# A change to a kernel

A Trainium2 kernel in raw Bass. Each change is traced through the code before it is run; then its result is given, and at the end why.

## The inputs

The reference program's inputs, by name, type and shape:

~~~text
x: float32 [4096, 128]
adj: float32 [4096, 4096]
L0_gnn_kernel: float32 [128, 128]
L0_gnn_bias: float32 [128]
L0_gnn_beta: float32 [4096]
L1_gnn_W: float32 [128, 256]
L1_gnn_b: float32 [128]
L2_gnn_W: float32 [128, 128]
L2_gnn_b: float32 [128]
L2_gnn_gamma: float32 [128]
L2_gnn_beta: float32 [128]
L3_gnn_W_self: float32 [128, 128]
L3_gnn_W_neigh: float32 [128, 128]
~~~

## The kernel

This version passes the check below.

~~~python
from contextlib import ExitStack
import concourse.bass as bass
from concourse import mybir
NODES, FEATURES, LAYERS = 4096, 128, 4
P, QUADRANTS, QUAD = 128, 4, 32
CHUNK = 512
CHUNKS = NODES // CHUNK
GROUPS = CHUNK // QUAD
BLOCKS = NODES // P
BLOCK_SET = 4
PAIRS = BLOCKS // 2
SLABS = 2
WIDTH = NODES // SLABS // QUADRANTS
SLAB_PAIRS = PAIRS // SLABS
RAW_RING, TURNED_RING = 3, 8
FOLDS, FOLD_GROUPS = 4, 4
HALF = WIDTH // 2
PIECES = 4
DEGREE, CONCAT, BATCHNORM, SAGE = range(4)
SLAB_COUNT = LAYERS * CHUNKS * SLABS
LOAD = 16 * QUADRANTS
LOOPS = 16 * 9
CONSTANTS = 16 * 9
EPS = 1e-5
SLOPE = 0.2
WEIGHTS_AT, OWN_AT = 1, 12
EPILOGUE_AT = (10, 11, 12, 14)
def pair_blocks(k, n):
    t, i = divmod(n, SLAB_PAIRS)
    if k == 0 and t == 0:
        piece, two = divmod(i, 2)
        return t, [(P * piece + QUAD * s, BLOCK_SET * s + piece) for s in (2 * two, 2 * two + 1)]
    s, h = divmod(i, 2)
    return t, [(P * b + QUAD * s, BLOCK_SET * (BLOCK_SET * t + s) + b) for b in (2 * h, 2 * h + 1)]
def gnn_layers(nc, x, adj, w_degree, bias_degree, self_loop, w_concat, bias_concat, w_batch, bias_batch,
               gamma, shift_batch, w_self, w_neighbour, out):
    f32 = mybir.dt.float32
    ACT, ALU, AXIS = mybir.ActivationFunctionType, mybir.AluOpType, mybir.AxisListType
    adj_slabs = adj.rearrange("(a g s r) (t q f) -> a s t q r g f", a=SLABS, g=GROUPS, r=QUAD, t=SLABS, q=QUADRANTS)
    x_by_chunk = x.rearrange("(a q b s j) d -> a s q j b d", a=SLABS, q=QUADRANTS, b=BLOCK_SET, j=QUAD)
    out_by_chunk = out.rearrange("(a q b s j) d -> a s q j b d", a=SLABS, q=QUADRANTS, b=BLOCK_SET, j=QUAD)
    loops_by_slab = self_loop.rearrange("(a q b s j) -> a q s b j", a=SLABS, q=QUADRANTS, b=BLOCK_SET, j=QUAD)
    with ExitStack() as ctx:
        def sbuf(name, shape, dtype=f32):
            return ctx.enter_context(nc.sbuf_tensor(name, shape, dtype))
        def psum(name, shape):
            return ctx.enter_context(nc.psum_tensor(name, shape, f32))
        def sem(name):
            return ctx.enter_context(nc.semaphore(name))
        raw = sbuf("raw", [P, RAW_RING, GROUPS, WIDTH])
        turned = sbuf("turned", [P, TURNED_RING, 2, CHUNK])
        even = sbuf("even", [P, BLOCKS, FEATURES])
        odd = sbuf("odd", [P, BLOCKS, FEATURES])
        projected = sbuf("projected", [P, BLOCKS, FEATURES])
        folds = projected[:, :, :].rearrange("p (i a) d -> p i (a d)", i=FOLDS).rearrange(
            "p i (g f) -> p i g f", g=FOLD_GROUPS)
        products = odd[:, :, :].rearrange("p (c b) d -> p c (b d)", c=CHUNKS)
        agg_t = sbuf("agg_t", [P, CHUNK])
        own_t = sbuf("own_t", [P, CHUNK])
        output_t = sbuf("output_t", [P, CHUNK])
        new = sbuf("new", [P, 2, BLOCK_SET, FEATURES])
        biased = sbuf("biased", [P, BLOCK_SET, FEATURES])
        own_rows = sbuf("own_rows", [P, BLOCK_SET, FEATURES])
        diagonal = sbuf("diagonal", [P, BLOCK_SET, P])
        normed_t = sbuf("normed_t", [P, 2, CHUNK])
        w1 = normed_t[:, 0, 0:2 * FEATURES]
        loops_raw = normed_t[0:BLOCKS, 1, 0:P]
        stats = sbuf("stats", [P, 2, BLOCK_SET, 6])
        mean_var = sbuf("mean_var", [P, 2, BLOCK_SET, 2])
        var_eps = sbuf("var_eps", [P, 2, BLOCK_SET])
        std = sbuf("std", [P, 2, BLOCK_SET])
        rstd = sbuf("rstd", [P, 2, BLOCK_SET])
        newton = sbuf("newton", [P, 2, BLOCK_SET])
        minus_mean = sbuf("minus_mean", [P, 2, BLOCK_SET])
        row_parts = sbuf("row_parts", [P, 2, SLABS, GROUPS])
        row_degrees = sbuf("row_degrees", [P, BLOCK_SET])
        degree = sbuf("degree", [P, BLOCK_SET])
        clipped = sbuf("clipped", [P, BLOCK_SET])
        inv_looped = sbuf("inv_looped", [P, BLOCK_SET])
        inv_degree = sbuf("inv_degree", [P, BLOCKS])
        bn_stats = sbuf("bn_stats", [P, CHUNKS, 6])
        bn_mean_var = sbuf("bn_mean_var", [P, 2])
        bn_var_eps = sbuf("bn_var_eps", [P, 1])
        bn_std = sbuf("bn_std", [P, 1])
        bn_rstd = sbuf("bn_rstd", [P, 1])
        bn_newton = sbuf("bn_newton", [P, 1])
        bn_scale = sbuf("bn_scale", [P, 1])
        bn_mean = sbuf("bn_mean", [P, 1])
        bn_shift = sbuf("bn_shift", [P, 1])
        ident = sbuf("ident", [P, P])
        fold = sbuf("fold", [P, QUADRANTS, QUAD])
        loop_rows = sbuf("loop_rows", [P, BLOCKS])
        w0 = sbuf("w0", [P, FEATURES])
        w1_t = sbuf("w1_t", [P, 2, FEATURES])
        w2 = sbuf("w2", [P, FEATURES])
        w3_self = sbuf("w3_self", [P, FEATURES])
        w3_neighbour = sbuf("w3_neighbour", [P, FEATURES])
        bias0 = sbuf("bias0", [P, 1, FEATURES])
        bias1 = sbuf("bias1", [P, 1, FEATURES])
        bias2 = sbuf("bias2", [P, 1])
        gamma2 = sbuf("gamma2", [P, 1])
        beta2 = sbuf("beta2", [P, 1])
        agg = psum("agg", [P, 2, CHUNK])
        y = psum("y", [P, CHUNK])
        y_own = psum("y_own", [P, CHUNK])
        own_turned = psum("own_turned", [P, CHUNK])
        rows_turned = psum("rows_turned", [P, 2, CHUNK])
        sums = psum("sums", [P, CHUNK])
        y_rows = y[:, :].rearrange("p (b d) -> p b d", b=BLOCK_SET)
        y_own_rows = y_own[:, :].rearrange("p (b d) -> p b d", b=BLOCK_SET)
        def operand_of(layer):
            return (even, odd, projected, odd)[layer]
        def input_of(layer):
            return (even, odd, even, odd)[layer]
        def output_of(layer):
            return (odd, even, odd, even)[layer]
        def chunk_blocks(c):
            return slice(BLOCK_SET * c, BLOCK_SET * (c + 1))
        def lanes(q):
            return slice(QUAD * q, QUAD * (q + 1))
        def columns(b):
            return slice(P * b, P * (b + 1))
        piece_loaded = [sem(f"piece_loaded_{i}") for i in range(PIECES)]
        slab_loaded = [sem(f"slab_loaded_{i}") for i in range(RAW_RING)]
        x_loaded = [sem(f"x_loaded_{c}") for c in range(CHUNKS)]
        loops_loaded, constants_loaded = sem("loops_loaded"), sem("constants_loaded")
        stored = sem("stored")
        pair_turned, pair_used = sem("pair_turned"), sem("pair_used")
        ident_made, zeros_made = sem("ident_made"), sem("zeros_made")
        loops_turned, loops_placed = sem("loops_turned"), sem("loops_placed")
        w1_turned, w1_placed, self_made = sem("w1_turned"), sem("w1_placed"), sem("self_made")
        rows_folded, rows_summed = sem("rows_folded"), sem("rows_summed")
        diagonal_made, loops_added, biased_made = sem("diagonal_made"), sem("loops_added"), sem("biased_made")
        degree_done, degree_copied, inverse_ready = sem("degree_done"), sem("degree_copied"), sem("inverse_ready")
        agg_copied, y_done, y_read = sem("agg_copied"), sem("y_done"), sem("y_read")
        own_flipped, own_copied = sem("own_flipped"), sem("own_copied")
        own_done, own_rows_copied = sem("own_done"), sem("own_rows_copied")
        output_flipped, output_copied = sem("output_flipped"), sem("output_copied")
        projected_done, projected_copied = sem("projected_done"), sem("projected_copied")
        var_ready, std_ready, norm_ready, x_normed = sem("var_ready"), sem("std_ready"), sem("norm_ready"), sem("x_normed")
        product_counted, product_copied = sem("product_counted"), sem("product_copied")
        bn_var_ready, bn_std_ready, bn_ready = sem("bn_var_ready"), sem("bn_std_ready"), sem("bn_ready")
        scaled, leaky_done, rows_flipped, residual_read = sem("scaled"), sem("leaky_done"), sem("rows_flipped"), sem("residual_read")
        vector_step = sem("vector_step")
        block = ctx.enter_context(nc.Block())
        def y_count(layer, c):
            return CHUNKS * (layer - (layer == SAGE)) + c + 1
        def own_count(layer, c):
            return (0 if layer == CONCAT else CHUNKS) + c + 1
        def free_slab(engine, i):
            held = i - RAW_RING
            engine.wait_ge(pair_turned, SLAB_PAIRS * (held + 1))
            if held < CHUNKS * SLABS:
                engine.wait_ge(rows_folded, FOLDS * (held + 1))
        def load_slab(engine, i, quadrants):
            k, t = divmod(i, SLABS)
            a, s = divmod(k % CHUNKS, BLOCK_SET)
            for q in quadrants:
                engine.dma_start(raw[lanes(q), i % RAW_RING, :, :], adj_slabs[a, s, t, q],
                                 ).then_inc(slab_loaded[i % RAW_RING], 16)
        def wait_slab(engine, i):
            if i == 0:
                for piece in range(PIECES):
                    engine.wait_ge(piece_loaded[piece], LOAD)
            else:
                engine.wait_ge(slab_loaded[i % RAW_RING], LOAD * (i // RAW_RING + (i % RAW_RING > 0)))
        @block.sync
        def _(sp):
            def store(c):
                sp.wait_ge(x_normed, CHUNKS * SAGE + c + 1)
                a, s = divmod(c, BLOCK_SET)
                for q in range(QUADRANTS):
                    sp.dma_start(out_by_chunk[a, s, q], even[lanes(q), chunk_blocks(c), :]).then_inc(stored, 16)
            for piece in range(PIECES):
                for q in (0, 2, 1, 3):
                    sp.dma_start(raw[lanes(q), 0, :, columns(piece)], adj_slabs[0, 0, 0, q][:, :, columns(piece)],
                                 ).then_inc(piece_loaded[piece], 16)
            for i in range(1, SLAB_COUNT):
                if i >= RAW_RING:
                    free_slab(sp, i)
                load_slab(sp, i, (0, 1))
                if i % SLABS == 0 and i >= SLABS * (CHUNKS * SAGE + 3):
                    store(i // SLABS - CHUNKS * SAGE - 3)
            for c in range(CHUNKS - 3, CHUNKS):
                store(c)
            sp.wait_ge(stored, LOAD * CHUNKS)
        @block.gpsimd
        def _(pool):
            nc.gpsimd.memset(ident[:, :], 0.0).then_inc(zeros_made, 1)
            nc.gpsimd.memset(fold[:, :, :], 0.0).then_inc(zeros_made, 1)
            pool.wait_ge(zeros_made, 2)
            nc.gpsimd.affine_select(out=ident[:, :], in_=ident[:, :], compare_op=ALU.not_equal, fill=1.0,
                                    base=0, pattern=[[-1, P]], channel_multiplier=1).then_inc(ident_made, 1)
            pool.wait_ge(ident_made, 1)
            squares = ident[:, :].rearrange("p (q j) -> p q j", q=QUADRANTS)
            for q in range(QUADRANTS):
                nc.gpsimd.tensor_tensor(fold[:, :, :], fold[:, :, :],
                                        squares[:, q:q + 1, :].to_broadcast([P, QUADRANTS, QUAD]),
                                        ALU.add).then_inc(ident_made, 1)
                pool.wait_ge(ident_made, q + 2)
            def fold_slab(i):
                wait_slab(pool, i)
                for f in range(FOLDS):
                    n = FOLDS * i + f
                    if n >= FOLDS:
                        pool.wait_ge(rows_summed, n - FOLDS + 1)
                    groups = slice(FOLD_GROUPS * f, FOLD_GROUPS * (f + 1))
                    nc.gpsimd.tensor_tensor(folds[:, f], raw[:, i % RAW_RING, groups, 0:HALF],
                                            raw[:, i % RAW_RING, groups, HALF:WIDTH], ALU.add).then_inc(rows_folded, 1)
            def make_diagonal(c):
                if c == 0:
                    pool.wait_ge(loops_placed, 1)
                else:
                    pool.wait_ge(loops_added, c)
                for b in range(BLOCK_SET):
                    made = nc.gpsimd.tensor_scalar(diagonal[:, b, :], ident[:, :],
                                                   loop_rows[:, BLOCK_SET * c + b:BLOCK_SET * c + b + 1], None, ALU.mult)
                made.then_inc(diagonal_made, 1)
            def make_biased(c):
                pool.wait_ge(x_loaded[c], LOAD)
                if c == 0:
                    pool.wait_ge(constants_loaded, CONSTANTS)
                else:
                    pool.wait_ge(y_read, c)
                nc.gpsimd.tensor_tensor(biased[:, :, :], even[:, chunk_blocks(c), :],
                                        bias0[:, :, :].to_broadcast([P, BLOCK_SET, FEATURES]),
                                        ALU.add).then_inc(biased_made, 1)
            fold_slab(0)
            make_diagonal(0)
            make_biased(0)
            fold_slab(1)
            for c in range(1, CHUNKS):
                fold_slab(SLABS * c)
                make_diagonal(c)
                fold_slab(SLABS * c + 1)
                make_biased(c)
            nc.gpsimd.tensor_tensor(w3_self[:, :], w3_self[:, :], ident[:, :], ALU.add).then_inc(self_made, 1)
        @block.scalar
        def _(act):
            def load_x(c):
                a, s = divmod(c, BLOCK_SET)
                for q in range(QUADRANTS):
                    act.dma_start(even[lanes(q), chunk_blocks(c), :], x_by_chunk[a, s, q]).then_inc(x_loaded[c], 16)
            def load_loops():
                for a in range(SLABS):
                    for q in range(QUADRANTS):
                        act.dma_start(loops_raw[GROUPS * a:GROUPS * (a + 1), lanes(q)], loops_by_slab[a, q],
                                      ).then_inc(loops_loaded, 16)
                act.dma_start(w1, w_concat).then_inc(loops_loaded, 16)
            def load_constants():
                act.dma_start(w0[:, :], w_degree).then_inc(constants_loaded, 16)
                act.dma_start(w2[:, :], w_batch).then_inc(constants_loaded, 16)
                act.dma_start(w3_self[:, :], w_self).then_inc(constants_loaded, 16)
                act.dma_start(w3_neighbour[:, :], w_neighbour).then_inc(constants_loaded, 16)
                act.dma_start(bias0[:, 0, :], bias_degree.partition_broadcast(P)).then_inc(constants_loaded, 16)
                act.dma_start(bias1[:, 0, :], bias_concat.partition_broadcast(P)).then_inc(constants_loaded, 16)
                for to, a in ((bias2, bias_batch), (gamma2, gamma), (beta2, shift_batch)):
                    act.dma_start(to[:, :], a.rearrange("(p a) -> p a", a=1)).then_inc(constants_loaded, 16)
            def sum_rows(c, t):
                for f in range(FOLDS):
                    act.wait_ge(rows_folded, FOLDS * (SLABS * c + t) + f + 1)
                    if t == 0 and f == 0 and c >= 2:
                        act.wait_ge(degree_done, c - 1)
                    for g in range(FOLD_GROUPS):
                        at = FOLD_GROUPS * f + g
                        done = nc.scalar.activation(folds[:, f, g, :], folds[:, f, g, :], ACT.Copy,
                                                    accum_out=row_parts[:, c % 2, t, at:at + 1])
                    done.then_inc(rows_summed, 1)
            def copy_degrees(c):
                act.wait_ge(degree_done, c + 1)
                if c > 0:
                    act.wait_ge(inverse_ready, 2 * c)
                for q in range(QUADRANTS):
                    done = nc.scalar.activation(row_degrees[lanes(q), :],
                                                sums[lanes(q), BLOCK_SET * q:BLOCK_SET * (q + 1)], ACT.Copy)
                done.then_inc(degree_copied, 1)
            def copy_agg(layer, c):
                e = CHUNKS * layer + c
                act.wait_ge(pair_used, PAIRS * (e + 1))
                if layer == BATCHNORM:
                    act.wait_ge(product_counted, c + 1)
                    nc.scalar.activation(products[:, c, :].rearrange("p (b q j) -> p b q j", b=BLOCK_SET, q=QUADRANTS),
                                         agg[:, e % 2, :].rearrange("p (q b j) -> p b q j", q=QUADRANTS, b=BLOCK_SET),
                                         ACT.Copy).then_inc(product_copied, 1)
                else:
                    before = y_count(layer, c) - 1
                    if before > 0:
                        act.wait_ge(y_done, before)
                    nc.scalar.activation(agg_t[:, :].rearrange("p (b q j) -> p b q j", b=BLOCK_SET, q=QUADRANTS),
                                         agg[:, e % 2, :].rearrange("p (q b j) -> p b q j", q=QUADRANTS, b=BLOCK_SET),
                                         ACT.Copy).then_inc(agg_copied, 1)
            def root(layer, c, parity):
                act.wait_ge(var_ready, CHUNKS * layer + c + 1)
                nc.scalar.activation(std[:, parity, :], var_eps[:, parity, :], ACT.Sqrt).then_inc(std_ready, 1)
            def normalize(layer, c):
                e = CHUNKS * layer + c
                act.wait_ge(norm_ready, e + 1)
                for b in range(BLOCK_SET):
                    done = nc.scalar.activation(output_of(layer)[:, BLOCK_SET * c + b, :], new[:, e % 2, b, :],
                                                ACT.Identity, scale=rstd[:, e % 2, b:b + 1],
                                                bias=minus_mean[:, e % 2, b:b + 1])
                done.then_inc(x_normed, 1)
            def copy_own(layer, c):
                n = own_count(layer, c)
                act.wait_ge(own_flipped, n)
                if n > 1:
                    act.wait_ge(y_done, y_count(layer, c) - 1)
                nc.scalar.activation(own_t[:, :], own_turned[:, :], ACT.Copy).then_inc(own_copied, 1)
            def copy_own_rows(c):
                act.wait_ge(own_done, c + 1)
                if c > 0:
                    act.wait_ge(y_read, y_count(SAGE, c) - 1)
                nc.scalar.activation(own_rows[:, :, :], y_own_rows, ACT.Copy).then_inc(own_rows_copied, 1)
            def copy_output(c):
                act.wait_ge(output_flipped, c + 1)
                if c > 0:
                    act.wait_ge(projected_done, c)
                nc.scalar.activation(output_t[:, :], rows_turned[:, 0, :], ACT.Copy).then_inc(output_copied, 1)
            def copy_projected(c):
                act.wait_ge(projected_done, c + 1)
                nc.scalar.activation(projected[:, chunk_blocks(c), :], y_own_rows, ACT.Copy).then_inc(projected_copied, 1)
            def scale_products(m):
                if m == 0:
                    act.wait_ge(bn_ready, 2)
                else:
                    act.wait_ge(product_copied, CHUNKS)
                if m >= 2:
                    act.wait_ge(rows_flipped, m - 1)
                nc.scalar.activation(normed_t[:, m % 2, :], products[:, m, :], ACT.Identity, scale=bn_scale[:, 0:1],
                                     bias=bn_shift[:, 0:1]).then_inc(scaled, 1)
            def load(i):
                if i < SLAB_COUNT:
                    if i >= RAW_RING:
                        free_slab(act, i)
                    load_slab(act, i, (2, 3))
            for c in range(CHUNKS):
                load_x(c)
                if c == 0:
                    load_loops()
                if c == 3:
                    load(1)
                    load_constants()
            load(2)
            load(3)
            sum_rows(0, 0)
            act.wait_ge(loops_turned, 1)
            nc.scalar.activation(loop_rows[:, :], sums[:, 0:BLOCKS], ACT.Copy).then_inc(loops_placed, 1)
            act.wait_ge(w1_turned, 1)
            nc.scalar.activation(w1_t[:, :, :], own_turned[:, 0:2 * FEATURES].rearrange("p (a b) -> p a b", a=2),
                                 ACT.Copy).then_inc(w1_placed, 1)
            load(4)
            sum_rows(0, 1)
            for c in range(1, CHUNKS):
                copy_agg(DEGREE, c - 1)
                load(SLABS * c + 3)
                copy_degrees(c - 1)
                sum_rows(c, 0)
                root(DEGREE, c - 1, (c - 1) % 2)
                normalize(DEGREE, c - 1)
                load(SLABS * c + 4)
                sum_rows(c, 1)
            for c in range(CHUNKS):
                before, last_c = (DEGREE, CHUNKS - 1) if c == 0 else (CONCAT, c - 1)
                copy_agg(before, last_c)
                load(SLABS * (CHUNKS * CONCAT + c) + 3)
                if before == DEGREE:
                    copy_degrees(last_c)
                e = CHUNKS * before + last_c
                root(before, last_c, e % 2)
                normalize(before, last_c)
                load(SLABS * (CHUNKS * CONCAT + c) + 4)
                if before == CONCAT:
                    copy_output(last_c)
                copy_own(CONCAT, c)
                if before == CONCAT:
                    copy_projected(last_c)
            copy_agg(CONCAT, CHUNKS - 1)
            load(SLABS * CHUNKS * BATCHNORM + 3)
            root(CONCAT, CHUNKS - 1, (CHUNKS * CONCAT + CHUNKS - 1) % 2)
            normalize(CONCAT, CHUNKS - 1)
            load(SLABS * CHUNKS * BATCHNORM + 4)
            copy_output(CHUNKS - 1)
            copy_projected(CHUNKS - 1)
            for c in range(1, CHUNKS):
                load(SLABS * (CHUNKS * BATCHNORM + c) + 3)
                copy_agg(BATCHNORM, c - 1)
                load(SLABS * (CHUNKS * BATCHNORM + c) + 4)
            load(SLABS * CHUNKS * SAGE + 3)
            copy_agg(BATCHNORM, CHUNKS - 1)
            act.wait_ge(bn_var_ready, 1)
            nc.scalar.activation(bn_std[:, :], bn_var_eps[:, :], ACT.Sqrt).then_inc(bn_std_ready, 1)
            scale_products(0)
            scale_products(1)
            for m in range(CHUNKS):
                root(BATCHNORM, m, m % 2)
                if m + 2 < CHUNKS:
                    scale_products(m + 2)
                normalize(BATCHNORM, m)
            load(SLABS * CHUNKS * SAGE + 4)
            for c in range(CHUNKS):
                if c > 0:
                    copy_agg(SAGE, c - 1)
                    load(SLABS * (CHUNKS * SAGE + c) + 3)
                    root(SAGE, c - 1, (c - 1) % 2)
                    normalize(SAGE, c - 1)
                    load(SLABS * (CHUNKS * SAGE + c) + 4)
                copy_own(SAGE, c)
                copy_own_rows(c)
            copy_agg(SAGE, CHUNKS - 1)
            root(SAGE, CHUNKS - 1, (CHUNKS - 1) % 2)
            normalize(SAGE, CHUNKS - 1)
        @block.vector
        def _(dve):
            steps = [0]
            def step(instruction):
                steps[0] += 1
                instruction.then_inc(vector_step, 1)
                dve.wait_ge(vector_step, steps[0])
            def turn(layer, c, n):
                k = CHUNKS * layer + c
                p = PAIRS * k + n
                t, ((f, _), (g, _)) = pair_blocks(k, n)
                i = SLABS * k + t
                if i == 0:
                    if n % 2 == 0:
                        dve.wait_ge(piece_loaded[n // 2], LOAD)
                elif n % SLAB_PAIRS == 0:
                    wait_slab(dve, i)
                if p >= TURNED_RING:
                    dve.wait_ge(pair_used, p - TURNED_RING + 1)
                held = raw[:, i % RAW_RING, :, :]
                if g - f == QUAD:
                    squares = held[:, :, f:f + 2 * QUAD].rearrange("p g (b j) -> p g b j", b=2)
                else:
                    squares = held.rearrange("p g (b v) -> p g b v", b=BLOCK_SET)[
                        :, :, f // P:f // P + 2, f % P:f % P + QUAD]
                nc.vector.transpose(turned[:, p % TURNED_RING].rearrange("p b (g r) -> p g b r", g=GROUPS), squares,
                                    ).then_inc(pair_turned, 1)
            def invert(c):
                dve.wait_ge(degree_copied, c + 1)
                step(nc.vector.tensor_tensor(degree[:, :], row_degrees[:, :], loop_rows[:, chunk_blocks(c)], ALU.add))
                nc.vector.reciprocal(inv_looped[:, :], degree[:, :]).then_inc(inverse_ready, 1)
                step(nc.vector.tensor_scalar(clipped[:, :], row_degrees[:, :], 1.0, None, ALU.max))
                nc.vector.reciprocal(inv_degree[:, chunk_blocks(c)], clipped[:, :]).then_inc(inverse_ready, 1)
                dve.wait_ge(inverse_ready, 2 * c + 2)
            def free_new(e):
                if e >= 2:
                    dve.wait_ge(x_normed, e - 1)
            def combine(layer, c):
                e = CHUNKS * layer + c
                to = new[:, e % 2, :, :]
                if layer == BATCHNORM:
                    dve.wait_ge(pair_used, PAIRS * (e + 1))
                    nc.vector.bn_stats(bn_stats[:, c, :], agg[:, e % 2, :]).then_inc(product_counted, 1)
                    return
                free_new(e)
                dve.wait_ge(y_done, y_count(layer, c))
                if layer == CONCAT:
                    step(nc.vector.tensor_tensor(to, y_rows, bias1[:, :, :].to_broadcast([P, BLOCK_SET, FEATURES]),
                                                 ALU.add))
                    nc.vector.scalar_tensor_tensor(out=to, in0=to, scalar=0.0, in1=odd[:, chunk_blocks(c), :],
                                                   op0=ALU.max, op1=ALU.add).then_inc(y_read, 1)
                else:
                    if layer == DEGREE:
                        dve.wait_ge(biased_made, c + 1)
                    else:
                        dve.wait_ge(own_rows_copied, c + 1)
                    add = biased if layer == DEGREE else own_rows
                    for b in range(BLOCK_SET):
                        at = BLOCK_SET * c + b
                        inverse = inv_looped[:, b:b + 1] if layer == DEGREE else inv_degree[:, at:at + 1]
                        done = nc.vector.scalar_tensor_tensor(out=to[:, b, :], in0=y_rows[:, b, :], scalar=inverse,
                                                              in1=add[:, b, :], op0=ALU.mult, op1=ALU.add)
                    done.then_inc(y_read, 1)
                dve.wait_ge(y_read, y_count(layer, c))
            def statistics(e):
                for b in range(BLOCK_SET):
                    last = nc.vector.bn_stats(stats[:, e % 2, b, :], new[:, e % 2, b, :])
                step(last)
            def variances(e):
                for b in range(BLOCK_SET):
                    last = nc.vector.bn_aggr(mean_var[:, e % 2, b, :], stats[:, e % 2, b, :])
                step(last)
                nc.vector.tensor_scalar(var_eps[:, e % 2, :], mean_var[:, e % 2, :, 1], EPS, None,
                                        ALU.add).then_inc(var_ready, 1)
            def refine(r, root_of, square, scratch):
                step(nc.vector.reciprocal(r, root_of))
                step(nc.vector.scalar_tensor_tensor(out=scratch, in0=r, scalar=-0.5, in1=square,
                                                    op0=ALU.mult, op1=ALU.mult))
                step(nc.vector.tensor_tensor(scratch, scratch, r, ALU.mult))
                step(nc.vector.scalar_tensor_tensor(out=r, in0=scratch, scalar=1.5, in1=r,
                                                    op0=ALU.add, op1=ALU.mult))
            def factors(e):
                dve.wait_ge(std_ready, e + 1)
                refine(rstd[:, e % 2, :], std[:, e % 2, :], var_eps[:, e % 2, :], newton[:, e % 2, :])
                nc.vector.scalar_tensor_tensor(out=minus_mean[:, e % 2, :], in0=mean_var[:, e % 2, :, 0], scalar=-1.0,
                                               in1=rstd[:, e % 2, :], op0=ALU.mult, op1=ALU.mult).then_inc(norm_ready, 1)
            def epilogue(layer, c, part):
                e = CHUNKS * layer + c
                if part == 0:
                    if layer == DEGREE:
                        invert(c)
                    combine(layer, c)
                elif layer != BATCHNORM:
                    (statistics, variances, factors)[part - 1](e)
            def chunk(layer, c, last_layer, last_c):
                for n in range(PAIRS):
                    turn(layer, c, n)
                    if last_c is not None and n in EPILOGUE_AT:
                        epilogue(last_layer, last_c, EPILOGUE_AT.index(n))
            for layer in (DEGREE, CONCAT, BATCHNORM):
                for c in range(CHUNKS):
                    if layer == DEGREE and c == 0:
                        chunk(layer, c, None, None)
                    else:
                        chunk(layer, c, *((layer, c - 1) if c else (layer - 1, CHUNKS - 1)))
            for n in range(TURNED_RING):
                turn(SAGE, 0, n)
            combine(BATCHNORM, CHUNKS - 1)
            dve.wait_ge(product_counted, CHUNKS)
            step(nc.vector.bn_aggr(bn_mean_var[:, :], bn_stats[:, :, :].rearrange("p c s -> p (c s)")))
            nc.vector.tensor_scalar(bn_var_eps[:, :], bn_mean_var[:, 1:2], EPS, None, ALU.add).then_inc(bn_var_ready, 1)
            step(nc.vector.tensor_tensor(bn_mean[:, :], bn_mean_var[:, 0:1], bias2[:, :], ALU.add))
            step(nc.vector.tensor_tensor(bn_mean[:, :], bias2[:, :], bn_mean[:, :], ALU.subtract))
            dve.wait_ge(bn_std_ready, 1)
            refine(bn_rstd[:, :], bn_std[:, :], bn_var_eps[:, :], bn_newton[:, :])
            nc.vector.tensor_tensor(bn_scale[:, :], gamma2[:, :], bn_rstd[:, :], ALU.mult).then_inc(bn_ready, 1)
            dve.wait_ge(bn_ready, 1)
            step(nc.vector.tensor_tensor(bn_shift[:, :], bn_mean[:, :], bn_scale[:, :], ALU.mult))
            nc.vector.tensor_tensor(bn_shift[:, :], bn_shift[:, :], beta2[:, :], ALU.add).then_inc(bn_ready, 1)
            def leaky(m):
                dve.wait_ge(scaled, m + 1)
                nc.vector.scalar_tensor_tensor(out=normed_t[:, m % 2, :], in0=normed_t[:, m % 2, :], scalar=SLOPE,
                                               in1=normed_t[:, m % 2, :], op0=ALU.mult, op1=ALU.max,
                                               ).then_inc(leaky_done, 1)
            def add_residual(m):
                free_new(CHUNKS * BATCHNORM + m)
                dve.wait_ge(rows_flipped, m + 1)
                nc.vector.tensor_tensor(new[:, m % 2, :, :],
                                        rows_turned[:, m % 2, :].rearrange("p (b d) -> p b d", b=BLOCK_SET),
                                        even[:, chunk_blocks(m), :], ALU.add).then_inc(residual_read, 1)
                dve.wait_ge(residual_read, m + 1)
            leaky(0)
            leaky(1)
            for m in range(CHUNKS):
                e = CHUNKS * BATCHNORM + m
                add_residual(m)
                statistics(e)
                variances(e)
                if m + 2 < CHUNKS:
                    leaky(m + 2)
                factors(e)
                if m:
                    turn(SAGE, 0, TURNED_RING + m - 1)
            turn(SAGE, 0, PAIRS - 1)
            for c in range(1, CHUNKS):
                chunk(SAGE, c, SAGE, c - 1)
            for part in range(len(EPILOGUE_AT)):
                epilogue(SAGE, CHUNKS - 1, part)
        @block.tensor
        def _(pe):
            def multiply(layer, c, n):
                k = CHUNKS * layer + c
                p = PAIRS * k + n
                _, blocks = pair_blocks(k, n)
                if c == 0:
                    for _, at in blocks:
                        m = at // BLOCK_SET
                        if layer == DEGREE:
                            pe.wait_ge(x_loaded[m], LOAD)
                        elif layer == BATCHNORM:
                            pe.wait_ge(projected_copied, m + 1)
                        else:
                            pe.wait_ge(x_normed, CHUNKS * (layer - 1) + m + 1)
                if n == 0 and layer == SAGE and c < 2:
                    pe.wait_ge(product_copied, CHUNKS - 1 + c)
                if n == 0 and layer == BATCHNORM and c >= 2:
                    pe.wait_ge(product_copied, c - 1)
                pe.wait_ge(pair_turned, p + 1)
                for b, (_, at) in enumerate(blocks):
                    last = nc.tensor.matmul(agg[:, k % 2, :], operand_of(layer)[:, at, :], turned[:, p % TURNED_RING, b, :],
                                            start=n == 0 and b == 0, stop=n == PAIRS - 1 and b == 1)
                last.then_inc(pair_used, 1)
            def place():
                pe.wait_ge(loops_loaded, LOOPS)
                pe.wait_ge(ident_made, 1)
                nc.tensor.transpose(sums[:, 0:BLOCKS], loops_raw, ident[0:BLOCKS, 0:BLOCKS]).then_inc(loops_turned, 1)
                for a in range(2):
                    last = nc.tensor.transpose(own_turned[:, columns(a)], w1[:, columns(a)], ident[:, :])
                last.then_inc(w1_turned, 1)
            def add_loops(c):
                into = agg[:, c % 2, :].rearrange("p (q b j) -> p b q j", q=QUADRANTS, b=BLOCK_SET)
                pe.wait_ge(diagonal_made, c + 1)
                for b in range(BLOCK_SET):
                    last = nc.tensor.matmul(into[:, b], even[:, BLOCK_SET * c + b, :],
                                            diagonal[:, b, :].rearrange("p (q j) -> p q j", q=QUADRANTS),
                                            start=False, stop=False)
                last.then_inc(loops_added, 1)
            def flip_own(layer, c):
                n = own_count(layer, c)
                if n > 1:
                    pe.wait_ge(own_copied, n - 1)
                else:
                    pe.wait_ge(w1_placed, 1)
                pe.wait_ge(x_normed, CHUNKS * (layer - 1) + c + 1)
                for b in range(BLOCK_SET):
                    last = nc.tensor.transpose(own_turned[:, columns(b)], input_of(layer)[:, BLOCK_SET * c + b, :],
                                               ident[:, :])
                last.then_inc(own_flipped, 1)
            def own_products(c):
                pe.wait_ge(own_copied, own_count(SAGE, c))
                if c == 0:
                    pe.wait_ge(self_made, 1)
                    pe.wait_ge(projected_copied, CHUNKS)
                else:
                    pe.wait_ge(own_rows_copied, c)
                for b in range(BLOCK_SET):
                    last = nc.tensor.matmul(y_own[:, columns(b)], own_t[:, columns(b)], w3_self[:, :],
                                            start=True, stop=True)
                last.then_inc(own_done, 1)
            def degrees(c):
                pe.wait_ge(rows_summed, FOLDS * SLABS * (c + 1))
                if c == 0:
                    pe.wait_ge(loops_placed, 1)
                    pe.wait_ge(ident_made, 1 + QUADRANTS)
                else:
                    pe.wait_ge(degree_copied, c)
                for t in range(SLABS):
                    last = nc.tensor.matmul(sums[:, 0:GROUPS], fold[:, :, :].rearrange("p u j -> p (u j)"),
                                            row_parts[:, c % 2, t, :], start=t == 0, stop=t == SLABS - 1)
                last.then_inc(degree_done, 1)
            def weights(layer, c):
                if layer == BATCHNORM:
                    return
                if layer == DEGREE:
                    degrees(c)
                n = y_count(layer, c)
                pe.wait_ge(agg_copied, n)
                if n > 1:
                    pe.wait_ge(y_read, n - 1)
                else:
                    pe.wait_ge(constants_loaded, CONSTANTS)
                if layer == CONCAT:
                    pe.wait_ge(own_copied, own_count(layer, c))
                for b in range(BLOCK_SET):
                    if layer == CONCAT:
                        nc.tensor.matmul(y[:, columns(b)], own_t[:, columns(b)], w1_t[:, 0, :], start=True, stop=False)
                    by = (w0[:, :], w1_t[:, 1, :], None, w3_neighbour[:, :])[layer]
                    last = nc.tensor.matmul(y[:, columns(b)], agg_t[:, columns(b)], by, start=layer != CONCAT, stop=True)
                last.then_inc(y_done, 1)
            def flip_output(c):
                pe.wait_ge(x_normed, CHUNKS * CONCAT + c + 1)
                if c:
                    pe.wait_ge(output_copied, c)
                for b in range(BLOCK_SET):
                    last = nc.tensor.transpose(rows_turned[:, 0, columns(b)], even[:, BLOCK_SET * c + b, :], ident[:, :])
                last.then_inc(output_flipped, 1)
            def project(c):
                pe.wait_ge(output_copied, c + 1)
                if c:
                    pe.wait_ge(projected_copied, c)
                for b in range(BLOCK_SET):
                    last = nc.tensor.matmul(y_own[:, columns(b)], output_t[:, columns(b)], w2[:, :], start=True, stop=True)
                last.then_inc(projected_done, 1)
            def flip_products(m):
                pe.wait_ge(leaky_done, m + 1)
                if m >= 2:
                    pe.wait_ge(residual_read, m - 1)
                for b in range(BLOCK_SET):
                    last = nc.tensor.transpose(rows_turned[:, m % 2, columns(b)], normed_t[:, m % 2, columns(b)], ident[:, :])
                last.then_inc(rows_flipped, 1)
            def chunk(layer, c, last_layer, last_c):
                for n in range(PAIRS):
                    multiply(layer, c, n)
                    if layer == DEGREE and c == 0 and n == 3:
                        place()
                    if last_c is not None and n == WEIGHTS_AT:
                        weights(last_layer, last_c)
                    if last_layer == CONCAT and n == 10:
                        flip_output(last_c)
                    if n == OWN_AT:
                        if layer == DEGREE:
                            add_loops(c)
                        elif layer != BATCHNORM:
                            flip_own(layer, c)
                    if last_layer == CONCAT and n == 12:
                        project(last_c)
                    if layer == SAGE and n == 14:
                        own_products(c)
            for layer in (DEGREE, CONCAT, BATCHNORM):
                for c in range(CHUNKS):
                    if layer == DEGREE and c == 0:
                        chunk(layer, c, None, None)
                    else:
                        chunk(layer, c, *((layer, c - 1) if c else (layer - 1, CHUNKS - 1)))
            flip_products(0)
            flip_products(1)
            for n in range(PAIRS):
                multiply(SAGE, 0, n)
                if n % 2 == 0 and n // 2 + 2 < CHUNKS:
                    flip_products(n // 2 + 2)
                if n == OWN_AT:
                    flip_own(SAGE, 0)
                if n == 14:
                    own_products(0)
            for c in range(1, CHUNKS):
                chunk(SAGE, c, SAGE, c - 1)
            weights(SAGE, CHUNKS - 1)
_INS = ["x", "adj", "L0_gnn_kernel", "L0_gnn_bias", "L0_gnn_beta", "L1_gnn_W", "L1_gnn_b", "L2_gnn_W", "L2_gnn_b",
        "L2_gnn_gamma", "L2_gnn_beta", "L3_gnn_W_self", "L3_gnn_W_neigh"]
def kernel(**inputs):
    import numpy as np
    import concourse.bacc as bacc
    from concourse.bass_utils import run_bass_kernel_spmd
    nc = bacc.Bacc("TRN2", target_bir_lowering=False, num_devices=1)
    arrays, args = {}, []
    for name in _INS:
        a = np.ascontiguousarray(inputs[name])
        arrays[f"in_{name}"] = a
        args.append(nc.dram_tensor(f"in_{name}", a.shape, mybir.dt.from_np(a.dtype), kind="ExternalInput").ap())
    args.append(nc.dram_tensor("out", (NODES, FEATURES), mybir.dt.float32, kind="ExternalOutput").ap())
    gnn_layers(nc, *args)
    return run_bass_kernel_spmd(nc, [arrays], core_ids=[0]).results[0]["out"]
~~~

## The check

Each version is built for the chip and then run in the instruction-level simulator with its race detector on. The run must end, and the outputs must be finite and agree with the reference within bounds. A version can fail by a data race, a semaphore race, a deadlock, NaN or inf, wrong values, a read of memory that it has not written, or a refusal by the build. The simulator fills memory that was never written with NaN and refuses most reads of bytes that still belong to an earlier tile.

## Change 1, to the kernel above

~~~diff
--- before.py
+++ after.py
@@ -25,11 +25,13 @@
 SLOPE = 0.2
 WEIGHTS_AT, OWN_AT = 1, 12
 EPILOGUE_AT = (10, 11, 12, 14)
+def slab_part(k, t):
+    return SLABS - 1 - t if k == 0 else t
 def pair_blocks(k, n):
-    t, i = divmod(n, SLAB_PAIRS)
-    if k == 0 and t == 0:
+    t, i = slab_part(k, n // SLAB_PAIRS), n % SLAB_PAIRS
+    if k == 0 and n < SLAB_PAIRS:
         piece, two = divmod(i, 2)
-        return t, [(P * piece + QUAD * s, BLOCK_SET * s + piece) for s in (2 * two, 2 * two + 1)]
+        return t, [(P * piece + QUAD * s, BLOCK_SET * (BLOCK_SET * t + s) + piece) for s in (2 * two, 2 * two + 1)]
     s, h = divmod(i, 2)
     return t, [(P * b + QUAD * s, BLOCK_SET * (BLOCK_SET * t + s) + b) for b in (2 * h, 2 * h + 1)]
 def gnn_layers(nc, x, adj, w_degree, bias_degree, self_loop, w_concat, bias_concat, w_batch, bias_batch,
@@ -61,7 +63,6 @@
         new = sbuf("new", [P, 2, BLOCK_SET, FEATURES])
         biased = sbuf("biased", [P, BLOCK_SET, FEATURES])
         own_rows = sbuf("own_rows", [P, BLOCK_SET, FEATURES])
-        diagonal = sbuf("diagonal", [P, BLOCK_SET, P])
         normed_t = sbuf("normed_t", [P, 2, CHUNK])
         w1 = normed_t[:, 0, 0:2 * FEATURES]
         loops_raw = normed_t[0:BLOCKS, 1, 0:P]
@@ -106,6 +107,7 @@
         own_turned = psum("own_turned", [P, CHUNK])
         rows_turned = psum("rows_turned", [P, 2, CHUNK])
         sums = psum("sums", [P, CHUNK])
+        placed_ident = rows_turned[:, 0, 0:P].rearrange("p (q j) -> p q j", q=QUADRANTS)
         y_rows = y[:, :].rearrange("p (b d) -> p b d", b=BLOCK_SET)
         y_own_rows = y_own[:, :].rearrange("p (b d) -> p b d", b=BLOCK_SET)
         def operand_of(layer):
@@ -130,7 +132,7 @@
         loops_turned, loops_placed = sem("loops_turned"), sem("loops_placed")
         w1_turned, w1_placed, self_made = sem("w1_turned"), sem("w1_placed"), sem("self_made")
         rows_folded, rows_summed = sem("rows_folded"), sem("rows_summed")
-        diagonal_made, loops_added, biased_made = sem("diagonal_made"), sem("loops_added"), sem("biased_made")
+        ident_placed, biased_made = sem("ident_placed"), sem("biased_made")
         degree_done, degree_copied, inverse_ready = sem("degree_done"), sem("degree_copied"), sem("inverse_ready")
         agg_copied, y_done, y_read = sem("agg_copied"), sem("y_done"), sem("y_read")
         own_flipped, own_copied = sem("own_flipped"), sem("own_copied")
@@ -155,8 +157,9 @@
         def load_slab(engine, i, quadrants):
             k, t = divmod(i, SLABS)
             a, s = divmod(k % CHUNKS, BLOCK_SET)
+            part = slab_part(k, t)
             for q in quadrants:
-                engine.dma_start(raw[lanes(q), i % RAW_RING, :, :], adj_slabs[a, s, t, q],
+                engine.dma_start(raw[lanes(q), i % RAW_RING, :, :], adj_slabs[a, s, part, q],
                                  ).then_inc(slab_loaded[i % RAW_RING], 16)
         def wait_slab(engine, i):
             if i == 0:
@@ -173,7 +176,7 @@
                     sp.dma_start(out_by_chunk[a, s, q], even[lanes(q), chunk_blocks(c), :]).then_inc(stored, 16)
             for piece in range(PIECES):
                 for q in (0, 2, 1, 3):
-                    sp.dma_start(raw[lanes(q), 0, :, columns(piece)], adj_slabs[0, 0, 0, q][:, :, columns(piece)],
+                    sp.dma_start(raw[lanes(q), 0, :, columns(piece)], adj_slabs[0, 0, slab_part(0, 0), q][:, :, columns(piece)],
                                  ).then_inc(piece_loaded[piece], 16)
             for i in range(1, SLAB_COUNT):
                 if i >= RAW_RING:
@@ -207,15 +210,6 @@
                     groups = slice(FOLD_GROUPS * f, FOLD_GROUPS * (f + 1))
                     nc.gpsimd.tensor_tensor(folds[:, f], raw[:, i % RAW_RING, groups, 0:HALF],
                                             raw[:, i % RAW_RING, groups, HALF:WIDTH], ALU.add).then_inc(rows_folded, 1)
-            def make_diagonal(c):
-                if c == 0:
-                    pool.wait_ge(loops_placed, 1)
-                else:
-                    pool.wait_ge(loops_added, c)
-                for b in range(BLOCK_SET):
-                    made = nc.gpsimd.tensor_scalar(diagonal[:, b, :], ident[:, :],
-                                                   loop_rows[:, BLOCK_SET * c + b:BLOCK_SET * c + b + 1], None, ALU.mult)
-                made.then_inc(diagonal_made, 1)
             def make_biased(c):
                 pool.wait_ge(x_loaded[c], LOAD)
                 if c == 0:
@@ -226,12 +220,10 @@
                                         bias0[:, :, :].to_broadcast([P, BLOCK_SET, FEATURES]),
                                         ALU.add).then_inc(biased_made, 1)
             fold_slab(0)
-            make_diagonal(0)
             make_biased(0)
             fold_slab(1)
             for c in range(1, CHUNKS):
                 fold_slab(SLABS * c)
-                make_diagonal(c)
                 fold_slab(SLABS * c + 1)
                 make_biased(c)
             nc.gpsimd.tensor_tensor(w3_self[:, :], w3_self[:, :], ident[:, :], ALU.add).then_inc(self_made, 1)
@@ -333,21 +325,21 @@
                     if i >= RAW_RING:
                         free_slab(act, i)
                     load_slab(act, i, (2, 3))
-            for c in range(CHUNKS):
+            for c in (*range(BLOCK_SET, CHUNKS), *range(BLOCK_SET)):
                 load_x(c)
-                if c == 0:
+                if c == BLOCK_SET:
                     load_loops()
-                if c == 3:
+                if c == CHUNKS - 1:
                     load(1)
                     load_constants()
-            load(2)
-            load(3)
-            sum_rows(0, 0)
             act.wait_ge(loops_turned, 1)
             nc.scalar.activation(loop_rows[:, :], sums[:, 0:BLOCKS], ACT.Copy).then_inc(loops_placed, 1)
             act.wait_ge(w1_turned, 1)
             nc.scalar.activation(w1_t[:, :, :], own_turned[:, 0:2 * FEATURES].rearrange("p (a b) -> p a b", a=2),
                                  ACT.Copy).then_inc(w1_placed, 1)
+            load(2)
+            load(3)
+            sum_rows(0, 0)
             load(4)
             sum_rows(0, 1)
             for c in range(1, CHUNKS):
@@ -419,8 +411,8 @@
             def turn(layer, c, n):
                 k = CHUNKS * layer + c
                 p = PAIRS * k + n
-                t, ((f, _), (g, _)) = pair_blocks(k, n)
-                i = SLABS * k + t
+                _, ((f, first), (g, second)) = pair_blocks(k, n)
+                i = SLABS * k + n // SLAB_PAIRS
                 if i == 0:
                     if n % 2 == 0:
                         dve.wait_ge(piece_loaded[n // 2], LOAD)
@@ -434,8 +426,20 @@
                 else:
                     squares = held.rearrange("p g (b v) -> p g b v", b=BLOCK_SET)[
                         :, :, f // P:f // P + 2, f % P:f % P + QUAD]
-                nc.vector.transpose(turned[:, p % TURNED_RING].rearrange("p b (g r) -> p g b r", g=GROUPS), squares,
-                                    ).then_inc(pair_turned, 1)
+                done = nc.vector.transpose(turned[:, p % TURNED_RING].rearrange("p b (g r) -> p g b r", g=GROUPS), squares)
+                own = [b for b, at in enumerate((first, second)) if layer == DEGREE and at // BLOCK_SET == c]
+                if own:
+                    step(done)
+                    if c == 0:
+                        dve.wait_ge(ident_placed, 1)
+                        dve.wait_ge(loops_placed, 1)
+                for b in own:
+                    at = (first, second)[b]
+                    crossing = turned[:, p % TURNED_RING, b].rearrange("p (q b r) -> p b q r", q=QUADRANTS, b=BLOCK_SET)[
+                        :, at % BLOCK_SET]
+                    done = nc.vector.scalar_tensor_tensor(out=crossing, in0=placed_ident, scalar=loop_rows[:, at:at + 1],
+                                                          in1=crossing, op0=ALU.mult, op1=ALU.add)
+                done.then_inc(pair_turned, 1)
             def invert(c):
                 dve.wait_ge(degree_copied, c + 1)
                 step(nc.vector.tensor_tensor(degree[:, :], row_degrees[:, :], loop_rows[:, chunk_blocks(c)], ALU.add))
@@ -584,18 +588,11 @@
             def place():
                 pe.wait_ge(loops_loaded, LOOPS)
                 pe.wait_ge(ident_made, 1)
+                nc.tensor.transpose(rows_turned[:, 0, 0:P], ident[:, :], ident[:, :]).then_inc(ident_placed, 1)
                 nc.tensor.transpose(sums[:, 0:BLOCKS], loops_raw, ident[0:BLOCKS, 0:BLOCKS]).then_inc(loops_turned, 1)
                 for a in range(2):
                     last = nc.tensor.transpose(own_turned[:, columns(a)], w1[:, columns(a)], ident[:, :])
                 last.then_inc(w1_turned, 1)
-            def add_loops(c):
-                into = agg[:, c % 2, :].rearrange("p (q b j) -> p b q j", q=QUADRANTS, b=BLOCK_SET)
-                pe.wait_ge(diagonal_made, c + 1)
-                for b in range(BLOCK_SET):
-                    last = nc.tensor.matmul(into[:, b], even[:, BLOCK_SET * c + b, :],
-                                            diagonal[:, b, :].rearrange("p (q j) -> p q j", q=QUADRANTS),
-                                            start=False, stop=False)
-                last.then_inc(loops_added, 1)
             def flip_own(layer, c):
                 n = own_count(layer, c)
                 if n > 1:
@@ -679,9 +676,7 @@
                     if last_layer == CONCAT and n == 10:
                         flip_output(last_c)
                     if n == OWN_AT:
-                        if layer == DEGREE:
-                            add_loops(c)
-                        elif layer != BATCHNORM:
+                        if layer in (CONCAT, SAGE):
                             flip_own(layer, c)
                     if last_layer == CONCAT and n == 12:
                         project(last_c)
~~~

### Trace

1. Hunks in order.
- `slab_part`, `pair_blocks`: for k=0 the two column slabs swap; pairs n<8 get block numbers from part 1.
- `diagonal` (SBUF) goes; `placed_ident` is a view of `rows_turned[:, 0, 0:P]`, PSUM.
- `diagonal_made`, `loops_added` go; `ident_placed` comes.
- `load_slab` and SP's piece loads use the part index.
- Pool loses `make_diagonal`.
- ACT loads x chunks 4..7, then 0..3, and places loops and w1 before `load(2)`.
- `turn` adds loop weights into `turned` with `scalar_tensor_tensor`.
- `place` transposes `ident` to PSUM; `add_loops` and its call go.

2. Slab indexing at k=0. For n=0, `slab_part(0, 0)` is 1; piece 0, s=0,1: f=0,32, at=16,20. SP fills ring slot 0 from `adj_slabs[0, 0, 1, q]`, so partition 32q+r holds columns 2048+512q+f. Block 16 is x chunk 4 (a=1, s=0), b=0: nodes 2048+512q+j. These match. n=7: piece 3, s=2,3: at=16+8+3=27 and 31; f=448,480; wait is `piece_loaded[3]`, right for columns 384..511. n=8: `pair_blocks` gives t=0, s=0, h=0: f=0,128, at=0,1. `turn` uses i=0+8//8=1, and `load_slab(1)` reads part `slab_part(0,1)`=0. The match holds. At n=15: s=3, h=1, at=14,15, f=352,480; within 512. Every block 0..31 occurs once. For k=1, `slab_part` returns t and the old mapping stands. Degree sums add both slabs, so their order is immaterial.

3. x readiness. PE with layer DEGREE, c=0 waits `x_loaded[m]` with m=at//4: n=0 gives 4,5; n=1 gives 6,7; n=8 gives 0; n=15 gives 3. All eight are waited on before c=1. ACT issues every x load before its first wait. `load_loops` runs at c=4; `load(1)` and `load_constants` at c=7. Each still runs once, so `LOOPS`=144 and `CONSTANTS`=144 are met.

4. Does the crossing land on the diagonal? `turned` column 32g+r is node 2048a+128g+32s+r of chunk k=(a,s). Partition 32q+j of block at=4k+b is node 2048a+512q+128b+32s+j. Equality needs g=4q+b and r=j. The view `"p (q b r) -> p b q r"` indexed by `at % BLOCK_SET` takes column (q, b, r), and `placed_ident[p, q, j]` is 1 at p=32q+j. This is exactly the diagonal. The weight is `loop_rows[:, at]`, which was column `BLOCK_SET * c + b` in the removed code. The previous matmul added even^T times diag to the same agg columns, so the sum is the same apart from rounding. Own pairs for c=1 are n=2,3 (at 4,5 and 6,7); for c=7, t=1, s=3, n=14,15 (at 28..31). `layer == DEGREE` keeps later layers out. Raw is not altered, so row degrees stay without loops, and `invert` adds them as before.

5. Is the new Vector instruction legal? out and in1 are [P,4,32] fp32 in SBUF, in0 is [P,4,32] fp32 in PSUM, the scalar is [P,1] in SBUF, and all start at partition 0. Only one tensor input comes from PSUM; the Trainium skill's page on PSUM allows at most one. Quadrants agree, so the hang condition of the VectorE page is not touched. Input and output elements coincide one for one, and an instruction with two tensor inputs has no 2-port mode.

6. Same-engine read after write. The STT reads what the transpose wrote. `step(done)` puts an increment on the transpose and waits for it before the STT, which meets the VectorE page's warning that DRAIN does not make such a read safe. With two own blocks, two STTs write disjoint b halves and only the second increments `pair_turned`. Could PE see the first unfinished? The Trainium skill's PSUM page calls VectorE's queue strict FIFO; both go through the one in-order datapath, and the later completion follows the earlier. Without own blocks `done` remains the transpose and carries only `pair_turned`. With them, the transpose carries only `vector_step`. Each instruction therefore has one update, and `pair_turned` still gains exactly one per pair.

7. Who writes `placed_ident` and `loop_rows` first? PE's new transpose of `ident`, after `ident_made` ≥ 1, increments `ident_placed`; DVE waits for it at c=0, n=8, before the first own read. Output [128,128] fp32 lies in one 2 KiB bank. `loop_rows` is written by ACT with `loops_placed`, also waited on by DVE there. Later reads follow in DVE program order, and nobody rewrites either during DEGREE.

8. When is the `rows_turned` bank 0 reused? The next writer is `flip_output(0)`, in CONCAT c=1, n=10. By then PE has waited `pair_turned` ≥ 16·9, beyond all DEGREE turns at 128, so the last STT read is finished. Bank count: agg 2, y, y_own, own_turned, rows_turned 2, sums, that is 8; nobody else touches bank 0 of `rows_turned` while DVE reads it. PE's neighbouring transposes go to `sums` and `own_turned`. No bank collision is open.

9. Deadlock at the start? DVE turns n=0..7 need only pieces from SP. PE multiplies n=0..3 need those and x chunks 4..7, then `place` needs loops and ident, all issued or made without waiting for ACT's later work. ACT waits `loops_turned`, copies, waits `w1_turned`, copies. DVE n=8 needs `slab_loaded[1]` ≥ 64 (SP's quadrants 0,1, ACT's `load(1)` 2,3), `pair_used` ≥ 1, and the two placements. No arrow returns. ACT's `load(3)` waits `pair_turned` ≥ 8 and `rows_folded` ≥ 4; Pool's first four folds wait on no sum. `load(4)` waits `pair_turned` ≥ 16 and `rows_folded` ≥ 8: by then ACT has done `sum_rows(0, 0)`, which releases folds 4..7, and DVE reaches 16 with PE using pairs 0..7. The cycle does not form.

10. Waits lost with Pool's block. `pool.wait_ge(loops_added, c)` guarded `diagonal` only. Does anything else lean on it? `fold_slab` has `rows_summed` and `wait_slab`; raw refill has `rows_folded`; `make_biased` has `x_loaded[c]` and `y_read`; the `w3_self` add follows `constants_loaded` in `make_biased(0)`; `row_parts` reuse has `degree_done`. Pool running farther ahead is bounded by these. `even` overwrites in CONCAT follow Pool's reads through `biased_made`, `y_read` and the norm chain.

11. Other reuse. `sums`: `degrees(0)` waits `loops_placed`. `own_turned`: `flip_own` first waits `w1_placed`. `normed_t` staging: ACT's later write follows its own waits on `loops_turned` and `w1_turned`. Ring reuse in `turned`: transpose waits `pair_used` before writing, the STT follows it. Raw reuse waits `pair_turned`, now later than the raw read, which is only stricter. No use of the deleted names remains in the printed code, and agg's group still opens at n=0, b=0 and closes at n=15. `layer in (CONCAT, SAGE)` gives the same `flip_own` calls as before.

12. Weighing: no fault was found. The riskiest new access is the STT reading `placed_ident` from PSUM and updating `turned` in place; `dve.wait_ge(ident_placed, 1)`, `dve.wait_ge(loops_placed, 1)` and `step(done)` close it before, and the last `done.then_inc(pair_turned, 1)` closes it after. The forecast is a pass.

Verdict before the run: it passes the check (chance of passing: 92 in 100).

### Result

The version passed the check. It also gave the right result on a Trainium2 chip.

## Why change 1 passed

A near version deadlocked:

~~~text
DeadlockException: Deadlock detected!
simulate(): machine quiescent with 19 timeline(s) still parked — deadlock:
  Core 0: PE waits for DVE, DVE waits for PE.
  Core 0: PE is stuck at I-3735 (Matmult, kernel.py:585): pair_turned (Sem118) is 0 and must be >= 1. DVE I-1588 (TensorScalarPtr, kernel.py:440) would add 1, but comes 1 instruction after I-1587, where DVE is stuck; 511 more instructions would add to it.
  Core 0: DVE is stuck at I-1587 (EventSemaphore, just before kernel.py:440): ident_placed (Sem129) is 0 and must be >= 1. PE I-3754 (Matmult, kern
~~~

From that version to this one:

~~~diff
--- before.py
+++ after.py
@@ -32,5 +32,5 @@
     if k == 0 and n < SLAB_PAIRS:
         piece, two = divmod(i, 2)
-        return t, [(P * piece + QUAD * s, BLOCK_SET * s + piece) for s in (2 * two, 2 * two + 1)]
+        return t, [(P * piece + QUAD * s, BLOCK_SET * (BLOCK_SET * t + s) + piece) for s in (2 * two, 2 * two + 1)]
     s, h = divmod(i, 2)
     return t, [(P * b + QUAD * s, BLOCK_SET * (BLOCK_SET * t + s) + b) for b in (2 * h, 2 * h + 1)]
~~~

The easiest place to break is the first chunk. In `turn`, a pair holding one of chunk 0's own blocks waits for `ident_placed` and `loops_placed` before it increments `pair_turned`. PE issues `place()` only after `multiply` at n == 3, and that needs pairs 0 to 3 turned. So the own blocks of chunk 0 (0 to 3) must not fall in pairs 0 to 3.

The line `BLOCK_SET * (BLOCK_SET * t + s) + piece` ensures this. With k == 0 and n < 8, `slab_part` gives t = 1, so pair 0 holds blocks 16 and 20, and the first eight pairs hold only blocks 16 to 31. `own` stays empty until n = 8 (blocks 0 and 1), when PE can already pass `place()`.

The near version has `BLOCK_SET * s + piece`, so pair 0 claims blocks 0 and 4. Block 0 satisfies `at // BLOCK_SET == c`. DVE then stops at I-1587 for `ident_placed`, one instruction before I-1588, which would raise `pair_turned`. PE stops at I-3735 for `pair_turned` ≥ 1, ahead of I-3754. The message prints both sides of the cycle. The rule comes from the code: a queue parked on a wait cannot reach the increment that the other queue needs. That index would also pair columns from node 2048 on with low-numbered feature blocks; its wrong values are not run.

The trace in hindsight. The forecast was right. Step 2 (blocks 16 and 20 at n=0, blocks 0 and 1 at n=8) together with step 9 (pairs 0 to 7 need only pieces, no arrow returns) decided it. One false statement, step 6: "Each instruction therefore has one update". Every own pair has two own blocks, so the first `scalar_tensor_tensor` carries no update, the transpose carries `vector_step` and the second carries `pair_turned`. The count of `pair_turned` is unharmed. Step 12 named the PSUM read as riskiest; the near version shows the block numbering deserved that place. The simulator pass settles the start-up cycle and the diagonal placement there; the chip run gave the right result too. No step rested on left-out lines.

To carry over. When a producer gains a wait on something its consumer issues later in its own queue, compute which iteration first takes that wait, and check that the consumer reaches the increment using earlier iterations alone.
